# A change to a kernel

A Trainium2 kernel in raw Bass. Each change is traced through the code before it is run; then its result is given, and at the end why.

## The inputs

From the reference program:

~~~python
kernel_name = 'mk_flamingo_gated_d1_seqx_r4_4848b8'
~~~

The reference program's inputs, by name, type and shape:

~~~text
x: float32 [16, 112, 512]
ctx_2048: float32 [16, 375, 512]
mask_BxS2_ik0: int32 [16, 375]
g_xattn: float32 [1]
g_ffn: float32 [1]
L0_xattn_Wq: float32 [512, 512]
L0_xattn_bq: float32 [512]
L0_xattn_Wk: float32 [512, 512]
L0_xattn_bk: float32 [512]
L0_xattn_Wv: float32 [512, 512]
L0_xattn_bv: float32 [512]
L0_xattn_Wo: float32 [512, 512]
L0_xattn_bo: float32 [512]
L0_xattn_ln_gamma: float32 [512]
L0_xattn_ln_beta: float32 [512]
L0_xattn_residual_scale: float32 []
L0_ffn_lut: float32 [16]
L0_ffn_gate_idx: int32 [1376, 512]
L0_ffn_up_idx: int32 [1376, 512]
L0_ffn_down_idx: int32 [512, 1376]
~~~

## The kernel

This version passes the check below. Parts that the changes do not touch are left out, as marked.

~~~python
from contextlib import ExitStack
import concourse.bass as bass
from concourse import mybir
B, S, T, H, NH = 16, 112, 375, 512, 16
INTER = 1376
P = 128
HD = H // NH
KT = H // P
HG = P // HD
NG = NH // HG
TT = 3
TP = T // TT
TE = T + 1
ROWS = B * S
CB = 4
NC = B // CB
CH = CB * S
GC = HG * S
JT = -(-INTER // P)
JW = [min(P, INTER - j * P) for j in range(JT)]
JCOL = [j * (2 * KT * P + H) for j in range(JT)]
WCOLS = JCOL[-1] + 2 * KT * JW[-1] + H
LP = 448
LB = 2
LW = LB * LP
LREST = WCOLS - B * LW
PRE = [min(LW, LREST - i * LW) for i in range(-(-LREST // LW))]
LPRE = sum(-(-w // LP) for w in PRE)
PER_M = -(-LPRE * 8 // (NC * KT))
LUT = 16
NPAIR = LUT // 2
MASK_BITS = 14
EPS_LN = 1e-5
EPS_PROBS = 1e-8
SCORE_SCALE = HD ** -0.5
CLIP_HI = float(2.718281828459045 ** 50.0)
CLIP_LO = float(2.718281828459045 ** -50.0)
RES_MAX = 0.3
def flamingo_kernel(nc, ins, out_t):
    fp32, fp32r, bf16 = mybir.dt.float32, mybir.dt.float32r, mybir.dt.bfloat16
    i32, u16 = mybir.dt.int32, mybir.dt.uint16
    ALU = mybir.AluOpType
    ACT = mybir.ActivationFunctionType
    def need(engine, sem, value):
        if isinstance(value, int) and value <= 0:
            return
        assert isinstance(value, int) or value.min_val > 0
        engine.wait_ge(sem, value)
# ... lines 49 to 51 left out
    q_dram = nc.dram_tensor("q_parts", (P, 2, NG, ROWS), fp32, kind="Internal").ap()
    w_dram = nc.dram_tensor("w_parts", (P, 2, WCOLS), fp32, kind="Internal").ap()
    xn_dram = nc.dram_tensor("xn_parts", (P, 2, KT, ROWS), fp32, kind="Internal").ap()
    x1_dram = nc.dram_tensor("x1_rows_t", (P, KT, ROWS), fp32, kind="Internal").ap()
    top = ExitStack()
    with top:
        def sb(stack, name, shape, dt=fp32):
            return stack.enter_context(nc.sbuf_tensor(name, shape, dt))
        def ps(stack, name, shape, dt=fp32):
            return stack.enter_context(nc.psum_tensor(name, shape, dt))
        def sem(name):
            return top.enter_context(nc.semaphore(name))
# ... lines 64 to 69 left out
        lut = sb(top, "lut", [P, LUT])
        lut_step = sb(top, "lut_step", [P, NPAIR])
        gates = sb(top, "gates", [P, 2])
        tanh_g = sb(top, "tanh_g", [P, 2])
# ... lines 74 to 86 left out
        idx = sb(att, "idx", [P, LW], i32)
# ... lines 88 to 107 left out
        c_mask = sem("c_mask")
        c_w = [sem(f"c_w{i}") for i in range(2)]
        c_x = [sem(f"c_x{i}") for i in range(2)]
        c_idx = sem("c_idx")
        c_ident = sem("c_ident")
        neg_half_set = sem("neg_half_set")
        tanh_done = sem("tanh_done")
        consts_done = sem("consts_done")
# ... lines 116 to 132 left out
        bits_done = sem("bits_done")
# ... lines 134 to 139 left out
        w_stored = [sem(f"w_stored{i}") for i in range(2)]
        def lookup_masks(dve, r, n, width):
            need(dve, pair_done, NPAIR * n)
            low = idx[:].bitcast(u16)[:, 0:2 * width:2]
            nc.vector.tensor_scalar(bit0[:, 0:width], low, 1, None, ALU.bitwise_and).then_inc(bits_done, 1)
            nc.vector.tensor_scalar(pair_id[:, 0:width], low, MASK_BITS, None, ALU.bitwise_and).then_inc(bits_done, 1)
            need(dve, picked, 7 * n)
            dve.wait_ge(bits_done, 2 * r + 2)
            for j in range(1, NPAIR):
                nc.vector.tensor_scalar(pair_mask[:, j, 0:width], pair_id[:, 0:width], float(2 * j), None,
                                        ALU.is_equal).then_inc(masks_done, 1)
# ... lines 151 to 169 left out
        def lookup_hi(act, r, n, k, width):
            act.wait_ge(picked, 7 * (n + 1))
            need(act, w_stored[k], 32 * r)
            nc.scalar.activation(w_hi[k][:, 0:width], w_val[k][:, 0:width], ACT.Copy).then_inc(w_hi_done, 1)
        def lookup_lo(pool, n, k, width):
            pool.wait_ge(w_hi_done, n + 1)
            nc.gpsimd.tensor_tensor(w_lo[k][:, 0:width], w_val[k][:, 0:width], w_hi[k][:, 0:width],
                                    ALU.subtract).then_inc(w_lo_done, 1)
        def lookup_store(sp, n, k, width, col):
            sp.wait_ge(w_lo_done, n + 1)
            sp.dma_start(w_dram[:, 0, bass.ds(col, width)], w_hi[k][:, 0:width].bitcast(fp32))\
                .then_inc(w_stored[k], 16)
            sp.dma_start(w_dram[:, 1, bass.ds(col, width)], w_lo[k][:, 0:width].bitcast(fp32))\
                .then_inc(w_stored[k], 16)
        pre_pieces, col = [], B * LW
        for r, total in enumerate(PRE):
            for k in range(-(-total // LP)):
                pre_pieces.append((r, len(pre_pieces), k, min(LP, total - k * LP), col))
                col += pre_pieces[-1][3]
        assert len(pre_pieces) == LPRE and all(-(-w // LP) == LB for w in PRE)
        N_CONST = 11
        pre_steps = [(r, n, k, w, j) for r, n, k, w, _ in pre_pieces for j in range(NPAIR)]
        hs_banks = score_ps + pv_ps
        with nc.Block() as block:
            @block.sync
            def _(sp):
                sp.dma_start(xq[0][:], ins["x4"][0]).then_inc(c_x[0], 16)
                sp.dma_start(stage[0][:], ins["wq"]).then_inc(c_w[0], 16)
                sp.dma_start(idx[:, 0:PRE[0]], ins["idx"][:, B * LW:B * LW + PRE[0]]).then_inc(c_idx, 16)
                sp.dma_start(xq[1][:], ins["x4"][1]).then_inc(c_x[1], 16)
                for tile, name in ((bq, "bq"), (bk, "bk"), (bv, "bv"), (bo, "bo"), (gamma, "gamma"), (beta, "beta"),
                                   (lut, "lut")):
# ... lines 202 to 207 left out
                sp.wait_ge(wq_lo, 1)
                sp.dma_start(stage[0][:], ins["wv"]).then_inc(c_w[0], 16)
                sp.wait_ge(hs_done, CB)
                sp.dma_start(xq[0][:], ins["x4"][2]).then_inc(c_x[0], 16)
                stores = iter(pre_pieces)
                stored = [0]
                def store_next():
                    lookup_store(sp, *next(stores)[1:])
                for c in range(NC):
                    for m in range(KT):
                        sp.wait_ge(q_lo, KT * c + m + 1)
# ... lines 219 to 223 left out
                        if m == 3 and c == 0:
                            sp.wait_ge(hs_done, 2 * CB)
                            sp.dma_start(xq[1][:], ins["x4"][3]).then_inc(c_x[1], 16)
                        if m == 3 and c < len(PRE) - 1:
                            sp.wait_ge(bits_done, 2 * (c + 1))
                            sp.dma_start(idx[:, 0:PRE[c + 1]], ins["idx"][:, (B + c + 1) * LW:(B + c + 1) * LW + PRE[c + 1]])\
                                .then_inc(c_idx, 16)
                        done = ((KT * c + m) * PER_M - NPAIR + 1) // NPAIR
                        while done > stored[0] and stored[0] < LPRE:
                            store_next()
                            stored[0] += 1
                while stored[0] < LPRE:
                    store_next()
                    stored[0] += 1
                for i in range(2):
                    sp.wait_ge(q_stored[i], 16 * NC * KT // 2)
            @block.gpsimd
            def _(pool):
# ... lines 242 to 258 left out
                def split_lo(i, dst):
                    pool.wait_ge(wsplit_hi, i + 1)
                    nc.gpsimd.tensor_tensor(dst[1][:], stage[i % 2][:], dst[0][:], ALU.subtract).then_inc(w_lo_pool, 1)
                low = iter(pre_pieces)
                normalise(0)
                normalise(1)
                split_lo(1, wk)
                normalise(2)
                for _ in range(1):
                    _, n, k, width, _ = next(low)
                    lookup_lo(pool, n, k, width)
                split_lo(2, wv)
                _, n, k, width, _ = next(low)
                lookup_lo(pool, n, k, width)
                normalise(3)
                split_lo(3, wo)
                for _, n, k, width, _ in low:
                    lookup_lo(pool, n, k, width)
            @block.scalar
            def _(act):
                def split_hi(i, dst):
                    act.wait_ge(c_w[i % 2], 16 * (i // 2 + 1))
                    nc.scalar.activation(dst[0][:], stage[i % 2][:], ACT.Copy).then_inc(wsplit_hi, 1)
                def hs_high(c):
                    for k in range(KT):
                        act.wait_ge(hs_tr, KT * c + k + 1)
                        if k == 0:
                            need(act, q_mm, KT * (c - 1))
                        nc.scalar.activation(hs_t[c % 2][0][:, k, :], hs_banks[k][:, 0:CH], ACT.Copy).then_inc(hs_hi, 1)
                steps = iter(pre_steps)
                def look(count):
                    for _ in range(count):
                        step = next(steps, None)
                        if step:
                            lookup_pair(act, *step)
                            if step[4] == NPAIR - 2 and step[1] > 0:
                                lookup_hi(act, *pre_pieces[step[1] - 1][:4])
                split_hi(0, wq)
                act.wait_ge(c_const, 16 * N_CONST)
                nc.scalar.activation(tanh_g[:], gates[:], ACT.Tanh).then_inc(tanh_done, 1)
                nc.scalar.activation(bv_p[0][:], bv[:].unsqueeze(2).broadcast_to([P, KT, S]), ACT.Copy).then_inc(bv_split, 1)
                hs_high(0)
                split_hi(1, wk)
                act.wait_ge(consts_done, 1)
                for c in range(NC):
                    for m in range(KT):
                        if m == 2 and c + 1 < NC:
                            hs_high(c + 1)
                        act.wait_ge(q_mm, KT * c + m + 1)
                        need(act, q_stored[m % 2], 16 * ((KT * c + m) // 2))
                        nc.scalar.activation(q_out[:, m % 2, 0, :], work[m % 2][:, 0:CH], ACT.Identity,
                                             bias=bq[:, m:m + 1]).then_inc(q_hi, 1)
                        look(PER_M)
                    if c < 2:
                        split_hi(c + 2, (wv, wo)[c])
                look(len(pre_steps))
                lookup_hi(act, *pre_pieces[-1][:4])
            @block.vector
            def _(dve):
                def stats(c):
                    dve.wait_ge(c_x[c % 2], 16 * (c // 2 + 1))
                    for i in range(CB):
                        nc.vector.bn_stats(qstats[:, i, :], xq[c % 2][:, i, :]).then_inc(q_stats, 1)
                    dve.wait_ge(q_stats, 2 * CB * c + CB)
                    need(dve, hs_done, CB * c)
                    for i in range(CB):
                        nc.vector.bn_aggr(qmv[:, i, :], qstats[:, i, :]).then_inc(q_stats, 1)
                def hs_low(c):
                    for k in range(KT):
                        dve.wait_ge(hs_hi, KT * c + k + 1)
                        nc.vector.tensor_tensor(hs_t[c % 2][1][:, k, :], hs_banks[k][:, 0:CH], hs_t[c % 2][0][:, k, :],
                                                ALU.subtract).then_inc(hs_lo, 1)
                def masks(r):
                    dve.wait_ge(c_idx, 16 * (r + 1))
                    lookup_masks(dve, r, LB * r, PRE[r])
                steps = iter(pre_steps)
                def look(count):
                    for _ in range(count):
                        r, n, k, width, j = next(steps, (0, 0, 0, 0, 0))
                        if j > 0:
                            lookup_pick(dve, r, n, k, width, j)
                        if j == NPAIR - 1 and k == LB - 1 and r + 1 < len(PRE):
                            masks(r + 1)
                stats(0)
                dve.wait_ge(wsplit_hi, 1)
                nc.vector.tensor_tensor(wq[1][:], stage[0][:], wq[0][:], ALU.subtract).then_inc(wq_lo, 1)
                hs_low(0)
                stats(1)
                dve.wait_ge(c_const, 16 * N_CONST)
                nc.vector.tensor_tensor(lut_step[:], lut[:, 1:LUT:2], lut[:, 0:LUT:2], ALU.subtract).then_inc(consts_done, 1)
                masks(0)
                nc.vector.tensor_scalar(res[:, 0:1], res[:, 0:1], 0.0, RES_MAX, ALU.max, ALU.min).then_inc(cap_done, 1)
                dve.wait_ge(tanh_done, 1)
                nc.vector.tensor_scalar(gamma[:], gamma[:], tanh_g[:, 0:1], None, ALU.mult).then_inc(cap_done, 1)
                nc.vector.tensor_scalar(beta[:], beta[:], tanh_g[:, 0:1], None, ALU.mult).then_inc(cap_done, 1)
                dve.wait_ge(cap_done, 1)
# ... lines 355 to 361 left out
                for c in range(NC):
                    for m in range(KT):
                        if m == 2 and c + 1 < NC:
                            hs_low(c + 1)
                        dve.wait_ge(q_hi, KT * c + m + 1)
                        nc.vector.scalar_tensor_tensor(q_out[:, m % 2, 1, :], work[m % 2][:, 0:CH], bq[:, m:m + 1],
                                                       q_out[:, m % 2, 0, :], ALU.add, ALU.subtract).then_inc(q_lo, 1)
                        look(PER_M)
                        if m == 2 and c + 2 < NC:
                            stats(c + 2)
                look(len(pre_steps))
                dve.wait_ge(bo_mm, 1)
                nc.vector.tensor_tensor(bo[0:S, :], work[0][0:S, :], bo[0:S, :], ALU.add).then_inc(cap_done, 1)
            @block.tensor
            def _(pe):
# ... lines 377 to 459 left out
            return pv_ps[half][row:row + HD, 0:4 * S].rearrange("p (g u s) -> p g u s", g=2, u=2)[:, :, u, :]
        LN = 7
        LNP = 7
        R0 = len(PRE)
        N0 = LPRE
        def live(b):
            return not isinstance(b, int) or 0 <= b < B
        def all_iterations(engine, iteration):
            for b in range(-1, 3):
                iteration(b, b % 2)
            with engine.Fori(3, B - 4, 2) as i:
                iteration(i, 1)
                iteration(i + 1, 0)
            for b in range(B - 3, B + 2):
                iteration(b, b % 2)
        with nc.Block() as block:
# ... lines 476 to 591 left out
            def _(act):
                def split_ctx(n, s):
                    act.wait_ge(ctx_loaded, 16 * (n + 1))
                    need(act, v_mm, TT * (n - 1))
                    nc.scalar.activation(ctx_t[s][0][:, :, 0:T], ctx_in[:], ACT.Copy).then_inc(ctx_hi, 1)
# ... lines 597 to 634 left out
                def x1_copy(b):
                    act.wait_ge(x1_tr, b + 1)
                    nc.scalar.activation(x1_t[:], work[1][:, 0:KT * S].rearrange("p (k s) -> p k s", k=KT),
                                         ACT.Copy).then_inc(x1_copied, 1)
                def iteration(b, s):
                    steps = iter([(R0 + b, N0 + LB * b + k, k, LP, j) for k in range(LB) for j in range(NPAIR)])
                    def ex(g, t):
                        if live(b):
                            exp(b, g, t)
                    def look():
                        if live(b):
                            lookup_pair(act, *next(steps))
# ... lines 647 to 649 left out
                    def va(t):
                        if live(b + 1):
                            value(b + 1, 1 - s, t)
                    ex(0, 0); look(); ex(0, 1)
                    if live(b - 1):
                        lookup_hi(act, R0 + b - 1, N0 + LB * (b - 1) + 1, 1, LP)
                    kh(0); look(); ex(0, 2)
                    if live(b - 1):
                        sums(b - 1, 1)
# ... lines 659 to 673 left out
                        x1_copy(b - 2)
                    look(); va(1)
                    if live(b):
                        lookup_hi(act, R0 + b, N0 + LB * b, 0, LP)
                    look(); look(); va(2)
                split_ctx(0, 0)
                all_iterations(act, iteration)
            @block.vector
            def _(dve):
# ... lines 683 to 736 left out
                def xn_low(b):
                    dve.wait_ge(xn_hi, b + 1)
                    nc.vector.tensor_tensor(xn_p[:, 1, :, :], work[1][:, 0:KT * S].rearrange("p (k s) -> p k s", k=KT),
                                            xn_p[:, 0, :, :], ALU.subtract).then_inc(xn_lo, 1)
                def iteration(b, s):
                    steps = iter([(R0 + b, N0 + LB * b + k, k, LP, j) for k in range(LB) for j in range(1, NPAIR)])
                    def cl(g, t):
                        if live(b):
                            clip(b, g, t)
# ... lines 746 to 748 left out
                    def look():
                        if live(b):
                            lookup_pick(dve, *next(steps))
                    def lns(b, *ks):
                        if live(b):
                            for k in ks:
                                ln(b, k)
# ... lines 756 to 769 left out
                        next_masks(b + 1)
                def next_masks(b):
                    dve.wait_ge(idx_loaded, 16 * (b + 1))
                    lookup_masks(dve, R0 + b, N0 + LB * b, LW)
                all_iterations(dve, iteration)
            @block.gpsimd
            def _(pool):
                def split_ctx(n, s):
                    pool.wait_ge(ctx_hi, n + 1)
                    nc.gpsimd.tensor_tensor(ctx_t[s][1][:, :, 0:T], ctx_in[:], ctx_t[s][0][:, :, 0:T], ALU.subtract)\
                        .then_inc(ctx_lo, 1)
# ... lines 781 to 784 left out
                def att_low(b):
                    pool.wait_ge(att_hi, b + 1)
                    nc.gpsimd.tensor_tensor(att_p[1][:], att_t[:], att_p[0][:], ALU.subtract).then_inc(att_lo, 1)
# ... lines 788 to 816 left out
                def iteration(b, s):
                    def lns(b, *ks):
                        if live(b):
                            for k in ks:
                                ln(b, k)
                    if live(b - 1):
                        lookup_lo(pool, N0 + LB * (b - 1) + 1, 1, LP)
                    lns(b - 2, 3, 4)
                    if live(b - 1):
                        att_low(b - 1)
                        add_beta(b - 1, 1 - s)
                    lns(b - 2, 5, 6)
                    if live(b + 2):
                        split_ctx(b + 2, s)
                    if live(b):
                        lookup_lo(pool, N0 + LB * b, 0, LP)
                    lns(b - 1, 0, 1, 2)
                split_ctx(0, 0)
                all_iterations(pool, iteration)
            @block.sync
            def _(sp):
                def load_ctx(n):
                    need(sp, ctx_lo, n)
                    sp.dma_start(ctx_in[:], ins["ctx"][n]).then_inc(ctx_loaded, 16)
                def load_q(b):
                    need(sp, scores_done, TT * NG * b)
                    for j in range(HG):
                        sp.dma_start(q_blk[j * HD:(j + 1) * HD, :, :, j * S:(j + 1) * S].bitcast(fp32),
                                     q_dram[j * HD:(j + 1) * HD, :, :, bass.ds(b * S, S)]).then_inc(q_loaded, 16)
                def load_x(b, s):
                    need(sp, xb_done, b - 1)
                    sp.dma_start(xr[s][:], ins["x"][bass.ds(b * S, S), :]).then_inc(x_loaded[s], 16)
                def load_idx(b):
                    sp.wait_ge(bits_done, 2 * (R0 + b))
                    sp.dma_start(idx[:], ins["idx"][:, bass.ds(b * LW, LW)]).then_inc(idx_loaded, 16)
                def store_rows(b):
                    sp.wait_ge(xn_lo, b + 1)
                    sp.dma_start(xn_dram[:, :, :, bass.ds(b * S, S)].rearrange("p a k s -> p (a k) s"),
                                 xn_p[:].rearrange("p a k s -> p (a k) s").bitcast(fp32)).then_inc(rows_stored, 16)
                    sp.wait_ge(x1_copied, b + 1)
                    sp.dma_start(x1_dram[:, :, bass.ds(b * S, S)], x1_t[:]).then_inc(rows_stored, 16)
                def iteration(b, s):
                    if live(b + 3):
                        load_ctx(b + 3)
                    if live(b - 1):
                        lookup_store(sp, N0 + LB * (b - 1) + 1, 1, LP, (b - 1) * LW + LP)
                    if live(b + 1) and live(b):
                        load_idx(b + 1)
                        load_q(b + 1)
                        load_x(b + 1, 1 - s)
                    if live(b - 2):
                        store_rows(b - 2)
                    if live(b):
                        lookup_store(sp, N0 + LB * b, 0, LP, b * LW)
                load_ctx(0)
                sp.wait_ge(zeroed, 7)
                load_q(0)
                load_idx(0)
                load_x(0, 0)
                load_ctx(1)
                all_iterations(sp, iteration)
                for k in range(LB):
                    sp.wait_ge(w_stored[k], 32 * (R0 + B))
                sp.wait_ge(rows_stored, 32 * B)
        att.close()
        ffn = ExitStack()
        wf = [sb(ffn, f"wf{i}", [P, WCOLS], fp32r) for i in range(2)]
        xf = [sb(ffn, f"xf{s}", [P, 2, KT, CH], fp32r) for s in range(2)]
        x1f = [sb(ffn, f"x1f{s}", [P, KT, CH]) for s in range(2)]
        silu = [sb(ffn, f"silu{s}", [P, CH]) for s in range(2)]
        hid = [sb(ffn, f"hid{s}", [P, CH]) for s in range(2)]
        hid_p = [[sb(ffn, f"hid_p{s}{i}", [P, CH], fp32r) for i in range(2)] for s in range(2)]
        wf_loaded = [sem(f"wf_loaded{j}") for j in range(JT)]
        xf_loaded = [sem(f"xf_loaded{s}") for s in range(2)]
        gate_mm = sem("gate_mm")
        up_mm = sem("up_mm")
        silu_done = sem("silu_done")
        hid_done = sem("hid_done")
        hid_hi = sem("hid_hi")
        hid_lo = sem("hid_lo")
        down_mm = sem("down_mm")
        down_all = sem("down_all")
        y_done = sem("y_done")
        y_stored = [sem(f"y_stored{s}") for s in range(2)]
        gate_ps, up_ps = work, score_ps
        acc = pv_ps + pair_ps
        PARTS = ((0, 0), (0, 1), (1, 0))
        FREE = 2
        def gate_w(a, j, k):
            return wf[a][:, JCOL[j] + k * JW[j]:JCOL[j] + (k + 1) * JW[j]]
        def up_w(a, j, k):
# ... lines 908 to 911 left out
        with nc.Block() as block:
            @block.sync
            def _(sp):
                def load_rows(c, s):
                    sp.dma_start(xf[s][:].rearrange("p a k s -> p (a k) s").bitcast(fp32),
                                 xn_dram[:, :, :, bass.ds(c * CH, CH)].rearrange("p a k s -> p (a k) s"))\
                        .then_inc(xf_loaded[s], 16)
                    sp.dma_start(x1f[s][:], x1_dram[:, :, bass.ds(c * CH, CH)]).then_inc(xf_loaded[s], 16)
                load_rows(0, 0)
                for j in range(JT):
                    end = JCOL[j + 1] if j + 1 < JT else WCOLS
                    for a in range(2):
                        sp.dma_start(wf[a][:, JCOL[j]:end].bitcast(fp32), w_dram[:, a, JCOL[j]:end]).then_inc(wf_loaded[j], 16)
                    if j == 1:
                        load_rows(1, 1)
                for c in range(NC):
                    s = c % 2
                    sp.wait_ge(y_done, KT * (c + 2))
                    sp.dma_start(out_t[:, :, c * CH:(c + 1) * CH].rearrange("k p s -> p k s"), x1f[s][:])\
                        .then_inc(y_stored[s], 16)
                    if c + 2 < NC:
                        sp.wait_ge(y_stored[s], 16 * (c // 2 + 1))
                        load_rows(c + 2, s)
                for s in range(2):
                    sp.wait_ge(y_stored[s], 16 * NC // 2)
            @block.tensor
            def _(pe):
                def up_units(c, s, j):
                    w = JW[j]
                    if j == 0:
                        pe.wait_ge(xf_loaded[s], 16 * (c + 2 - s))
                    pe.wait_ge(wf_loaded[j], 32)
                    for name, bank, wts, n_of, free, at in (
                            ("gate", gate_ps, gate_w, gate_mm, silu_done, JT * c + j - (j > 0) + FREE),
                            ("up", up_ps, up_w, up_mm, hid_done, JT * c + j - (j > 0) + FREE)):
# ... lines 947 to 962 left out
                def chunk(c, s):
                    for j in range(JT):
                        up_units(c, s, j)
                        if j > 0:
                            down_units(c, s, j - 1)
                    down_units(c, s, JT - 1)
# ... lines 969 to 973 left out
            def _(act):
                def silu_of(c, j):
                    w = JW[j]
                    act.wait_ge(gate_mm, JT * c + j + 1)
                    act.wait_ge(hid_done, JT * c + j - (j > 0) + FREE)
                    nc.scalar.activation(silu[j % 2][0:w, :], gate_ps[j % 2][0:w, 0:CH], ACT.Silu).then_inc(silu_done, 1)
                def high_of(c, j):
                    w = JW[j]
                    act.wait_ge(hid_done, JT * c + j + 1 + FREE)
                    act.wait_ge(down_mm, JT * c + j - (j > 0) + FREE)
                    nc.scalar.activation(hid_p[j % 2][0][0:w, :], hid[j % 2][0:w, :], ACT.Copy).then_inc(hid_hi, 1)
                act.sem_inc(silu_done, FREE)
                with act.Fori(0, NC, 1) as c:
                    for j in range(JT):
                        silu_of(c, j)
                        high_of(c, j)
            @block.vector
            def _(dve):
                def chunk(c, s):
                    for j in range(JT):
                        w = JW[j]
                        dve.wait_ge(silu_done, JT * c + j + 1 + FREE)
                        dve.wait_ge(up_mm, JT * c + j + 1)
                        dve.wait_ge(hid_lo, JT * c + j - (j > 0) + FREE)
                        nc.vector.tensor_tensor(hid[j % 2][0:w, :], silu[j % 2][0:w, :], up_ps[j % 2][0:w, 0:CH],
                                                ALU.mult).then_inc(hid_done, 1)
                        dve.wait_ge(hid_hi, JT * c + j + 1)
                        nc.vector.tensor_tensor(hid_p[j % 2][1][0:w, :], hid[j % 2][0:w, :], hid_p[j % 2][0][0:w, :],
                                                ALU.subtract).then_inc(hid_lo, 1)
                    dve.wait_ge(down_mm, JT * (c + 1) + FREE)
                    for m in range(KT):
                        nc.vector.scalar_tensor_tensor(x1f[s][:, m, :], acc[m][:, 0:CH], tanh_g[:, 1:2], x1f[s][:, m, :],
                                                       ALU.mult, ALU.add).then_inc(y_done, 1)
                dve.sem_inc(hid_done, FREE)
                dve.sem_inc(hid_lo, FREE)
                dve.sem_inc(y_done, KT)
                with dve.Fori(0, NC - 1, 2) as c:
                    chunk(c, 0)
                    chunk(c + 1, 1)
        ffn.close()
def kernel(**inputs):
    import numpy as np
# ... lines 1016 to 1058 left out
    ins = {n: nc.dram_tensor(f"in_{n}", v.shape, mb.dt.from_np(v.dtype), kind="ExternalInput").ap()
           for n, v in arrays.items()}
    out_t = nc.dram_tensor("out_t", (KT, P, ROWS), mb.dt.float32, kind="ExternalOutput").ap()
# ... lines 1062 to 1066 left out
~~~

## The check

Each version is built for the chip and then run in the instruction-level simulator with its race detector on. The run must end, and the outputs must be finite and agree with the reference within bounds. A version can fail by a data race, a semaphore race, a deadlock, NaN or inf, wrong values, a read of memory that it has not written, or a refusal by the build. The simulator fills memory that was never written with NaN and refuses most reads of bytes that still belong to an earlier tile. The race detector takes semaphore waits and drains, with what follows from them, as order. Queue order serves between TensorE's matmuls and transposes, except in the row-tile case below; on another engine it does not order a compute instruction's write after an earlier compute instruction's read, whatever the distance. It also counts as data races, when nothing orders them, two engines on one PSUM bank and 32-partition quadrant, reads included; two matmuls from different row tiles of one tiling mode into one bank and quadrant; and two Pool instructions in which different Q7 cores both read or both write the same 16 partitions, the cores being counted from each operand's start partition. A wait on an engine's compute instruction covers its earlier compute instructions. Most reads of SBUF or PSUM bytes last written under another tensor's name are refused, padding included.

## Change 1, to the kernel above

~~~diff
--- before.py
+++ after.py
@@ -20,13 +20,13 @@
 JW = [min(P, INTER - j * P) for j in range(JT)]
 JCOL = [j * (2 * KT * P + H) for j in range(JT)]
 WCOLS = JCOL[-1] + 2 * KT * JW[-1] + H
-LP = 448
+LATE = 2
+LATE_COL = JCOL[JT - LATE]
 LB = 2
+LP = LATE_COL // (B * LB)
 LW = LB * LP
-LREST = WCOLS - B * LW
-PRE = [min(LW, LREST - i * LW) for i in range(-(-LREST // LW))]
-LPRE = sum(-(-w // LP) for w in PRE)
-PER_M = -(-LPRE * 8 // (NC * KT))
+assert LW * B == LATE_COL
+LATE_PIECES = [(n, LATE_COL + n * LP, min(LP, WCOLS - LATE_COL - n * LP)) for n in range(-(-(WCOLS - LATE_COL) // LP))]
 LUT = 16
 NPAIR = LUT // 2
 MASK_BITS = 14
@@ -108,7 +108,6 @@
         c_mask = sem("c_mask")
         c_w = [sem(f"c_w{i}") for i in range(2)]
         c_x = [sem(f"c_x{i}") for i in range(2)]
-        c_idx = sem("c_idx")
         c_ident = sem("c_ident")
         neg_half_set = sem("neg_half_set")
         tanh_done = sem("tanh_done")
@@ -181,21 +180,13 @@
                 .then_inc(w_stored[k], 16)
             sp.dma_start(w_dram[:, 1, bass.ds(col, width)], w_lo[k][:, 0:width].bitcast(fp32))\
                 .then_inc(w_stored[k], 16)
-        pre_pieces, col = [], B * LW
-        for r, total in enumerate(PRE):
-            for k in range(-(-total // LP)):
-                pre_pieces.append((r, len(pre_pieces), k, min(LP, total - k * LP), col))
-                col += pre_pieces[-1][3]
-        assert len(pre_pieces) == LPRE and all(-(-w // LP) == LB for w in PRE)
         N_CONST = 11
-        pre_steps = [(r, n, k, w, j) for r, n, k, w, _ in pre_pieces for j in range(NPAIR)]
         hs_banks = score_ps + pv_ps
         with nc.Block() as block:
             @block.sync
             def _(sp):
                 sp.dma_start(xq[0][:], ins["x4"][0]).then_inc(c_x[0], 16)
                 sp.dma_start(stage[0][:], ins["wq"]).then_inc(c_w[0], 16)
-                sp.dma_start(idx[:, 0:PRE[0]], ins["idx"][:, B * LW:B * LW + PRE[0]]).then_inc(c_idx, 16)
                 sp.dma_start(xq[1][:], ins["x4"][1]).then_inc(c_x[1], 16)
                 for tile, name in ((bq, "bq"), (bk, "bk"), (bv, "bv"), (bo, "bo"), (gamma, "gamma"), (beta, "beta"),
                                    (lut, "lut")):
@@ -209,10 +200,6 @@
                 sp.dma_start(stage[0][:], ins["wv"]).then_inc(c_w[0], 16)
                 sp.wait_ge(hs_done, CB)
                 sp.dma_start(xq[0][:], ins["x4"][2]).then_inc(c_x[0], 16)
-                stores = iter(pre_pieces)
-                stored = [0]
-                def store_next():
-                    lookup_store(sp, *next(stores)[1:])
                 for c in range(NC):
                     for m in range(KT):
                         sp.wait_ge(q_lo, KT * c + m + 1)
@@ -224,17 +211,6 @@
                         if m == 3 and c == 0:
                             sp.wait_ge(hs_done, 2 * CB)
                             sp.dma_start(xq[1][:], ins["x4"][3]).then_inc(c_x[1], 16)
-                        if m == 3 and c < len(PRE) - 1:
-                            sp.wait_ge(bits_done, 2 * (c + 1))
-                            sp.dma_start(idx[:, 0:PRE[c + 1]], ins["idx"][:, (B + c + 1) * LW:(B + c + 1) * LW + PRE[c + 1]])\
-                                .then_inc(c_idx, 16)
-                        done = ((KT * c + m) * PER_M - NPAIR + 1) // NPAIR
-                        while done > stored[0] and stored[0] < LPRE:
-                            store_next()
-                            stored[0] += 1
-                while stored[0] < LPRE:
-                    store_next()
-                    stored[0] += 1
                 for i in range(2):
                     sp.wait_ge(q_stored[i], 16 * NC * KT // 2)
             @block.gpsimd
@@ -259,21 +235,13 @@
                 def split_lo(i, dst):
                     pool.wait_ge(wsplit_hi, i + 1)
                     nc.gpsimd.tensor_tensor(dst[1][:], stage[i % 2][:], dst[0][:], ALU.subtract).then_inc(w_lo_pool, 1)
-                low = iter(pre_pieces)
                 normalise(0)
                 normalise(1)
                 split_lo(1, wk)
                 normalise(2)
-                for _ in range(1):
-                    _, n, k, width, _ = next(low)
-                    lookup_lo(pool, n, k, width)
                 split_lo(2, wv)
-                _, n, k, width, _ = next(low)
-                lookup_lo(pool, n, k, width)
                 normalise(3)
                 split_lo(3, wo)
-                for _, n, k, width, _ in low:
-                    lookup_lo(pool, n, k, width)
             @block.scalar
             def _(act):
                 def split_hi(i, dst):
@@ -285,21 +253,12 @@
                         if k == 0:
                             need(act, q_mm, KT * (c - 1))
                         nc.scalar.activation(hs_t[c % 2][0][:, k, :], hs_banks[k][:, 0:CH], ACT.Copy).then_inc(hs_hi, 1)
-                steps = iter(pre_steps)
-                def look(count):
-                    for _ in range(count):
-                        step = next(steps, None)
-                        if step:
-                            lookup_pair(act, *step)
-                            if step[4] == NPAIR - 2 and step[1] > 0:
-                                lookup_hi(act, *pre_pieces[step[1] - 1][:4])
                 split_hi(0, wq)
                 act.wait_ge(c_const, 16 * N_CONST)
                 nc.scalar.activation(tanh_g[:], gates[:], ACT.Tanh).then_inc(tanh_done, 1)
                 nc.scalar.activation(bv_p[0][:], bv[:].unsqueeze(2).broadcast_to([P, KT, S]), ACT.Copy).then_inc(bv_split, 1)
                 hs_high(0)
                 split_hi(1, wk)
-                act.wait_ge(consts_done, 1)
                 for c in range(NC):
                     for m in range(KT):
                         if m == 2 and c + 1 < NC:
@@ -308,11 +267,8 @@
                         need(act, q_stored[m % 2], 16 * ((KT * c + m) // 2))
                         nc.scalar.activation(q_out[:, m % 2, 0, :], work[m % 2][:, 0:CH], ACT.Identity,
                                              bias=bq[:, m:m + 1]).then_inc(q_hi, 1)
-                        look(PER_M)
                     if c < 2:
                         split_hi(c + 2, (wv, wo)[c])
-                look(len(pre_steps))
-                lookup_hi(act, *pre_pieces[-1][:4])
             @block.vector
             def _(dve):
                 def stats(c):
@@ -328,17 +284,6 @@
                         dve.wait_ge(hs_hi, KT * c + k + 1)
                         nc.vector.tensor_tensor(hs_t[c % 2][1][:, k, :], hs_banks[k][:, 0:CH], hs_t[c % 2][0][:, k, :],
                                                 ALU.subtract).then_inc(hs_lo, 1)
-                def masks(r):
-                    dve.wait_ge(c_idx, 16 * (r + 1))
-                    lookup_masks(dve, r, LB * r, PRE[r])
-                steps = iter(pre_steps)
-                def look(count):
-                    for _ in range(count):
-                        r, n, k, width, j = next(steps, (0, 0, 0, 0, 0))
-                        if j > 0:
-                            lookup_pick(dve, r, n, k, width, j)
-                        if j == NPAIR - 1 and k == LB - 1 and r + 1 < len(PRE):
-                            masks(r + 1)
                 stats(0)
                 dve.wait_ge(wsplit_hi, 1)
                 nc.vector.tensor_tensor(wq[1][:], stage[0][:], wq[0][:], ALU.subtract).then_inc(wq_lo, 1)
@@ -346,7 +291,6 @@
                 stats(1)
                 dve.wait_ge(c_const, 16 * N_CONST)
                 nc.vector.tensor_tensor(lut_step[:], lut[:, 1:LUT:2], lut[:, 0:LUT:2], ALU.subtract).then_inc(consts_done, 1)
-                masks(0)
                 nc.vector.tensor_scalar(res[:, 0:1], res[:, 0:1], 0.0, RES_MAX, ALU.max, ALU.min).then_inc(cap_done, 1)
                 dve.wait_ge(tanh_done, 1)
                 nc.vector.tensor_scalar(gamma[:], gamma[:], tanh_g[:, 0:1], None, ALU.mult).then_inc(cap_done, 1)
@@ -366,10 +310,8 @@
                         dve.wait_ge(q_hi, KT * c + m + 1)
                         nc.vector.scalar_tensor_tensor(q_out[:, m % 2, 1, :], work[m % 2][:, 0:CH], bq[:, m:m + 1],
                                                        q_out[:, m % 2, 0, :], ALU.add, ALU.subtract).then_inc(q_lo, 1)
-                        look(PER_M)
                         if m == 2 and c + 2 < NC:
                             stats(c + 2)
-                look(len(pre_steps))
                 dve.wait_ge(bo_mm, 1)
                 nc.vector.tensor_tensor(bo[0:S, :], work[0][0:S, :], bo[0:S, :], ALU.add).then_inc(cap_done, 1)
             @block.tensor
@@ -460,8 +402,6 @@
             return pv_ps[half][row:row + HD, 0:4 * S].rearrange("p (g u s) -> p g u s", g=2, u=2)[:, :, u, :]
         LN = 7
         LNP = 7
-        R0 = len(PRE)
-        N0 = LPRE
         def live(b):
             return not isinstance(b, int) or 0 <= b < B
         def all_iterations(engine, iteration):
@@ -637,7 +577,7 @@
                     nc.scalar.activation(x1_t[:], work[1][:, 0:KT * S].rearrange("p (k s) -> p k s", k=KT),
                                          ACT.Copy).then_inc(x1_copied, 1)
                 def iteration(b, s):
-                    steps = iter([(R0 + b, N0 + LB * b + k, k, LP, j) for k in range(LB) for j in range(NPAIR)])
+                    steps = iter([(b, LB * b + k, k, LP, j) for k in range(LB) for j in range(NPAIR)])
                     def ex(g, t):
                         if live(b):
                             exp(b, g, t)
@@ -652,7 +592,7 @@
                             value(b + 1, 1 - s, t)
                     ex(0, 0); look(); ex(0, 1)
                     if live(b - 1):
-                        lookup_hi(act, R0 + b - 1, N0 + LB * (b - 1) + 1, 1, LP)
+                        lookup_hi(act, b - 1, LB * (b - 1) + 1, 1, LP)
                     kh(0); look(); ex(0, 2)
                     if live(b - 1):
                         sums(b - 1, 1)
@@ -674,7 +614,7 @@
                         x1_copy(b - 2)
                     look(); va(1)
                     if live(b):
-                        lookup_hi(act, R0 + b, N0 + LB * b, 0, LP)
+                        lookup_hi(act, b, LB * b, 0, LP)
                     look(); look(); va(2)
                 split_ctx(0, 0)
                 all_iterations(act, iteration)
@@ -739,7 +679,7 @@
                     nc.vector.tensor_tensor(xn_p[:, 1, :, :], work[1][:, 0:KT * S].rearrange("p (k s) -> p k s", k=KT),
                                             xn_p[:, 0, :, :], ALU.subtract).then_inc(xn_lo, 1)
                 def iteration(b, s):
-                    steps = iter([(R0 + b, N0 + LB * b + k, k, LP, j) for k in range(LB) for j in range(1, NPAIR)])
+                    steps = iter([(b, LB * b + k, k, LP, j) for k in range(LB) for j in range(1, NPAIR)])
                     def cl(g, t):
                         if live(b):
                             clip(b, g, t)
@@ -770,7 +710,7 @@
                         next_masks(b + 1)
                 def next_masks(b):
                     dve.wait_ge(idx_loaded, 16 * (b + 1))
-                    lookup_masks(dve, R0 + b, N0 + LB * b, LW)
+                    lookup_masks(dve, b, LB * b, LW)
                 all_iterations(dve, iteration)
             @block.gpsimd
             def _(pool):
@@ -820,7 +760,7 @@
                             for k in ks:
                                 ln(b, k)
                     if live(b - 1):
-                        lookup_lo(pool, N0 + LB * (b - 1) + 1, 1, LP)
+                        lookup_lo(pool, LB * (b - 1) + 1, 1, LP)
                     lns(b - 2, 3, 4)
                     if live(b - 1):
                         att_low(b - 1)
@@ -829,7 +769,7 @@
                     if live(b + 2):
                         split_ctx(b + 2, s)
                     if live(b):
-                        lookup_lo(pool, N0 + LB * b, 0, LP)
+                        lookup_lo(pool, LB * b, 0, LP)
                     lns(b - 1, 0, 1, 2)
                 split_ctx(0, 0)
                 all_iterations(pool, iteration)
@@ -847,7 +787,7 @@
                     need(sp, xb_done, b - 1)
                     sp.dma_start(xr[s][:], ins["x"][bass.ds(b * S, S), :]).then_inc(x_loaded[s], 16)
                 def load_idx(b):
-                    sp.wait_ge(bits_done, 2 * (R0 + b))
+                    sp.wait_ge(bits_done, 2 * (b))
                     sp.dma_start(idx[:], ins["idx"][:, bass.ds(b * LW, LW)]).then_inc(idx_loaded, 16)
                 def store_rows(b):
                     sp.wait_ge(xn_lo, b + 1)
@@ -859,7 +799,7 @@
                     if live(b + 3):
                         load_ctx(b + 3)
                     if live(b - 1):
-                        lookup_store(sp, N0 + LB * (b - 1) + 1, 1, LP, (b - 1) * LW + LP)
+                        lookup_store(sp, LB * (b - 1) + 1, 1, LP, (b - 1) * LW + LP)
                     if live(b + 1) and live(b):
                         load_idx(b + 1)
                         load_q(b + 1)
@@ -867,7 +807,7 @@
                     if live(b - 2):
                         store_rows(b - 2)
                     if live(b):
-                        lookup_store(sp, N0 + LB * b, 0, LP, b * LW)
+                        lookup_store(sp, LB * b, 0, LP, b * LW)
                 load_ctx(0)
                 sp.wait_ge(zeroed, 7)
                 load_q(0)
@@ -876,21 +816,34 @@
                 load_ctx(1)
                 all_iterations(sp, iteration)
                 for k in range(LB):
-                    sp.wait_ge(w_stored[k], 32 * (R0 + B))
+                    sp.wait_ge(w_stored[k], 32 * (B))
                 sp.wait_ge(rows_stored, 32 * B)
         att.close()
         ffn = ExitStack()
         wf = [sb(ffn, f"wf{i}", [P, WCOLS], fp32r) for i in range(2)]
         xf = [sb(ffn, f"xf{s}", [P, 2, KT, CH], fp32r) for s in range(2)]
-        x1f = [sb(ffn, f"x1f{s}", [P, KT, CH]) for s in range(2)]
+        x1f = sb(ffn, "x1f", [P, 2, KT, CH])
         silu = [sb(ffn, f"silu{s}", [P, CH]) for s in range(2)]
         hid = [sb(ffn, f"hid{s}", [P, CH]) for s in range(2)]
         hid_p = [[sb(ffn, f"hid_p{s}{i}", [P, CH], fp32r) for i in range(2)] for s in range(2)]
-        wf_loaded = [sem(f"wf_loaded{j}") for j in range(JT)]
+        idx2 = [sb(ffn, f"idx2{i}", [P, LP], i32) for i in range(2)]
+        bit0_2 = sb(ffn, "bit0_2", [P, LP], u16)
+        pair_id2 = sb(ffn, "pair_id2", [P, LP], u16)
+        pair_mask2 = sb(ffn, "pair_mask2", [P, NPAIR - 1, LP], u16)
+        pair_val = [sb(ffn, f"pair_val{i}", [P, LP]) for i in range(2)]
+        w_val2 = sb(ffn, "w_val2", [P, LP])
+        wf_loaded = [sem(f"wf_loaded{j}") for j in range(JT - LATE)]
         xf_loaded = [sem(f"xf_loaded{s}") for s in range(2)]
         gate_mm = sem("gate_mm")
         up_mm = sem("up_mm")
         silu_done = sem("silu_done")
+        late_idx = [sem(f"late_idx{i}") for i in range(2)]
+        late_bits = sem("late_bits")
+        late_masks = sem("late_masks")
+        late_pair = sem("late_pair")
+        late_picked = sem("late_picked")
+        late_hi = sem("late_hi")
+        late_lo = sem("late_lo")
         hid_done = sem("hid_done")
         hid_hi = sem("hid_hi")
         hid_lo = sem("hid_lo")
@@ -901,6 +854,7 @@
         gate_ps, up_ps = work, score_ps
         acc = pv_ps + pair_ps
         PARTS = ((0, 0), (0, 1), (1, 0))
+        LATE_RATE = 4
         FREE = 2
         def gate_w(a, j, k):
             return wf[a][:, JCOL[j] + k * JW[j]:JCOL[j] + (k + 1) * JW[j]]
@@ -916,18 +870,25 @@
                     sp.dma_start(xf[s][:].rearrange("p a k s -> p (a k) s").bitcast(fp32),
                                  xn_dram[:, :, :, bass.ds(c * CH, CH)].rearrange("p a k s -> p (a k) s"))\
                         .then_inc(xf_loaded[s], 16)
-                    sp.dma_start(x1f[s][:], x1_dram[:, :, bass.ds(c * CH, CH)]).then_inc(xf_loaded[s], 16)
+                    sp.dma_start(x1f[:, s, :, :], x1_dram[:, :, bass.ds(c * CH, CH)]).then_inc(xf_loaded[s], 16)
+                def load_idx(n, col, width):
+                    sp.dma_start(idx2[n % 2][:, 0:width], ins["idx"][:, col:col + width]).then_inc(late_idx[n % 2], 16)
                 load_rows(0, 0)
-                for j in range(JT):
-                    end = JCOL[j + 1] if j + 1 < JT else WCOLS
+                for piece in LATE_PIECES[:2]:
+                    load_idx(*piece)
+                for j in range(JT - LATE):
+                    end = JCOL[j + 1]
                     for a in range(2):
                         sp.dma_start(wf[a][:, JCOL[j]:end].bitcast(fp32), w_dram[:, a, JCOL[j]:end]).then_inc(wf_loaded[j], 16)
                     if j == 1:
                         load_rows(1, 1)
+                for n, col, width in LATE_PIECES[2:]:
+                    sp.wait_ge(late_bits, 2 * (n - 1))
+                    load_idx(n, col, width)
                 for c in range(NC):
                     s = c % 2
                     sp.wait_ge(y_done, KT * (c + 2))
-                    sp.dma_start(out_t[:, :, c * CH:(c + 1) * CH].rearrange("k p s -> p k s"), x1f[s][:])\
+                    sp.dma_start(out_t[:, :, c * CH:(c + 1) * CH].rearrange("k p s -> p k s"), x1f[:, s, :, :])\
                         .then_inc(y_stored[s], 16)
                     if c + 2 < NC:
                         sp.wait_ge(y_stored[s], 16 * (c // 2 + 1))
@@ -940,7 +901,11 @@
                     w = JW[j]
                     if j == 0:
                         pe.wait_ge(xf_loaded[s], 16 * (c + 2 - s))
-                    pe.wait_ge(wf_loaded[j], 32)
+                    if j < JT - LATE:
+                        pe.wait_ge(wf_loaded[j], 32)
+                    else:
+                        end = JCOL[j + 1] if j + 1 < JT else WCOLS
+                        pe.wait_ge(late_lo, -(-(end - LATE_COL) // LP))
                     for name, bank, wts, n_of, free, at in (
                             ("gate", gate_ps, gate_w, gate_mm, silu_done, JT * c + j - (j > 0) + FREE),
                             ("up", up_ps, up_w, up_mm, hid_done, JT * c + j - (j > 0) + FREE)):
@@ -982,34 +947,100 @@
                     act.wait_ge(hid_done, JT * c + j + 1 + FREE)
                     act.wait_ge(down_mm, JT * c + j - (j > 0) + FREE)
                     nc.scalar.activation(hid_p[j % 2][0][0:w, :], hid[j % 2][0:w, :], ACT.Copy).then_inc(hid_hi, 1)
+                def late_steps():
+                    for n, col, width in LATE_PIECES:
+                        for j in range(NPAIR):
+                            if j == 0:
+                                act.wait_ge(late_bits, 2 * n + 1)
+                                need(act, late_lo, n)
+                                out = w_val2
+                            else:
+                                need(act, late_picked, 7 * n + j - 2 - (j == 1))
+                                out = pair_val[j % 2]
+                            nc.scalar.activation(out[:, 0:width], bit0_2[:, 0:width], ACT.Identity,
+                                                 scale=lut_step[:, j:j + 1], bias=lut[:, 2 * j:2 * j + 1])\
+                                .then_inc(late_pair, 1)
+                            yield
+                        act.wait_ge(late_picked, 7 * (n + 1))
+                        nc.scalar.activation(wf[0][:, col:col + width], w_val2[:, 0:width], ACT.Copy).then_inc(late_hi, 1)
+                        yield
                 act.sem_inc(silu_done, FREE)
-                with act.Fori(0, NC, 1) as c:
+                late = late_steps()
+                for j in range(JT):
+                    for _ in range(LATE_RATE):
+                        next(late, None)
+                    silu_of(0, j)
+                    for _ in range(LATE_RATE):
+                        next(late, None)
+                    high_of(0, j)
+                with act.Fori(1, NC, 1) as c:
                     for j in range(JT):
                         silu_of(c, j)
                         high_of(c, j)
             @block.vector
             def _(dve):
-                def chunk(c, s):
-                    for j in range(JT):
-                        w = JW[j]
-                        dve.wait_ge(silu_done, JT * c + j + 1 + FREE)
-                        dve.wait_ge(up_mm, JT * c + j + 1)
-                        dve.wait_ge(hid_lo, JT * c + j - (j > 0) + FREE)
-                        nc.vector.tensor_tensor(hid[j % 2][0:w, :], silu[j % 2][0:w, :], up_ps[j % 2][0:w, 0:CH],
-                                                ALU.mult).then_inc(hid_done, 1)
-                        dve.wait_ge(hid_hi, JT * c + j + 1)
-                        nc.vector.tensor_tensor(hid_p[j % 2][1][0:w, :], hid[j % 2][0:w, :], hid_p[j % 2][0][0:w, :],
-                                                ALU.subtract).then_inc(hid_lo, 1)
+                def late_steps():
+                    for n, col, width in LATE_PIECES:
+                        dve.wait_ge(late_idx[n % 2], 16 * (n // 2 + 1))
+                        need(dve, late_pair, NPAIR * n)
+                        low = idx2[n % 2][:].bitcast(u16)[:, 0:2 * width:2]
+                        nc.vector.tensor_scalar(bit0_2[:, 0:width], low, 1, None, ALU.bitwise_and).then_inc(late_bits, 1)
+                        nc.vector.tensor_scalar(pair_id2[:, 0:width], low, MASK_BITS, None, ALU.bitwise_and)\
+                            .then_inc(late_bits, 1)
+                        yield
+                        dve.wait_ge(late_bits, 2 * n + 2)
+                        for j in range(1, NPAIR):
+                            nc.vector.tensor_scalar(pair_mask2[:, j - 1, 0:width], pair_id2[:, 0:width], float(2 * j),
+                                                    None, ALU.is_equal).then_inc(late_masks, 1)
+                        yield
+                        dve.wait_ge(late_masks, 7 * (n + 1))
+                        for j in range(1, NPAIR):
+                            if j > 1:
+                                dve.wait_ge(late_picked, 7 * n + j - 1)
+                            dve.wait_ge(late_pair, NPAIR * n + j + 1)
+                            nc.vector.copy_predicated(w_val2[:, 0:width], pair_mask2[:, j - 1, 0:width],
+                                                      pair_val[j % 2][:, 0:width]).then_inc(late_picked, 1)
+                            yield
+                def hidden(c, j):
+                    w = JW[j]
+                    dve.wait_ge(silu_done, JT * c + j + 1 + FREE)
+                    dve.wait_ge(up_mm, JT * c + j + 1)
+                    dve.wait_ge(hid_lo, JT * c + j - (j > 0) + FREE)
+                    nc.vector.tensor_tensor(hid[j % 2][0:w, :], silu[j % 2][0:w, :], up_ps[j % 2][0:w, 0:CH],
+                                            ALU.mult).then_inc(hid_done, 1)
+                def hidden_low(c, j):
+                    w = JW[j]
+                    dve.wait_ge(hid_hi, JT * c + j + 1)
+                    nc.vector.tensor_tensor(hid_p[j % 2][1][0:w, :], hid[j % 2][0:w, :], hid_p[j % 2][0][0:w, :],
+                                            ALU.subtract).then_inc(hid_lo, 1)
+                def output(c, s):
                     dve.wait_ge(down_mm, JT * (c + 1) + FREE)
                     for m in range(KT):
-                        nc.vector.scalar_tensor_tensor(x1f[s][:, m, :], acc[m][:, 0:CH], tanh_g[:, 1:2], x1f[s][:, m, :],
-                                                       ALU.mult, ALU.add).then_inc(y_done, 1)
+                        nc.vector.scalar_tensor_tensor(x1f[:, s, m, :], acc[m][:, 0:CH], tanh_g[:, 1:2],
+                                                       x1f[:, s, m, :], ALU.mult, ALU.add).then_inc(y_done, 1)
                 dve.sem_inc(hid_done, FREE)
                 dve.sem_inc(hid_lo, FREE)
                 dve.sem_inc(y_done, KT)
-                with dve.Fori(0, NC - 1, 2) as c:
-                    chunk(c, 0)
-                    chunk(c + 1, 1)
+                late = late_steps()
+                for j in range(JT):
+                    for _ in range(LATE_RATE):
+                        next(late, None)
+                    hidden(0, j)
+                    for _ in range(LATE_RATE):
+                        next(late, None)
+                    hidden_low(0, j)
+                output(0, 0)
+                with dve.Fori(1, NC, 1) as c:
+                    for j in range(JT):
+                        hidden(c, j)
+                        hidden_low(c, j)
+                    output(c, c % 2)
+            @block.gpsimd
+            def _(pool):
+                for n, col, width in LATE_PIECES:
+                    pool.wait_ge(late_hi, n + 1)
+                    nc.gpsimd.tensor_tensor(wf[1][:, col:col + width], w_val2[:, 0:width], wf[0][:, col:col + width],
+                                            ALU.subtract).then_inc(late_lo, 1)
         ffn.close()
 def kernel(**inputs):
     import numpy as np
~~~

### Trace

**Step 1, the diff in order.**
- Constants: `LATE`, `LATE_COL` and `LATE_PIECES` replace `PRE`, `LPRE` and `PER_M`; `LP` and `LW` are derived.
- First block: `c_idx`, the early idx loads, masks, picks, hi/lo splits and stores go, with ACT's `consts_done` wait.
- Attention block: the offsets `R0` and `N0` disappear from lookup calls and waits.
- FFN buffers: `x1f` becomes one tensor; `idx2`, `bit0_2`, `pair_id2`, `pair_mask2`, `pair_val`, `w_val2` and eight semaphores are added; `wf_loaded` shrinks.
- FFN SP: idx pieces are loaded; only stages 0..8 come from `w_dram`.
- FFN PE: the last two stages wait on `late_lo`.
- FFN ACT and DVE: generators interleave with peeled chunk 0, then `Fori(1, NC, 1)`; a Pool stream is added.

**Step 2, numbers.** KT=4 and JT=11. JCOL steps by 1536, so JCOL[9]=13824, JCOL[10]=15360, and WCOLS=15360+768+512=16640. LP=13824/32=432, LW=864, and 864·16=13824, so the assert holds. The late part has 2816 columns: six pieces of 432 and one of 224, ending at 16640. The column coverage is complete.

**Step 3, lost order in the first block.** Could a removed wait have been the only order for a same-engine write after read? On DVE, `stats(c)` rewrites `qstats`, which `bn_aggr` of c-1 reads. Before `stats(1)` comes `hs_low(0)`, waiting on `hs_hi`, which waits on `hs_tr`. The statistics-to-transpose link is in `normalise`, partly left out, but the `need(dve, hs_done, CB * c)` line shows it counts the same consumers. `stats(2)` follows `hs_low(1)`, and `stats(3)` follows `hs_low(2)`. ACT's bias `bq` is behind `c_const`, waited on before `tanh_g`. Its `q_out` rewrite waits on `q_stored`. The `consts_done` wait protected `lut_step`, which ACT now first uses in the next block. SP still ends on `q_stored`.

**Step 4, renumbered lookups.** Are the counts still equal? Bits add 2 per r, picks 7 per n, and stores 32 per r and k. All block-one increments vanished, so r=b and n=2b start at zero. `load_idx(0)` becomes a wait for 0, trivially met; `load_idx(b+1)` waits 2(b+1), b's bits. `lookup_hi` for b=0 passes 0 to `need` and returns; for b=3 in the register loop, `32*(b-1)` has minimum 64, satisfying the assert. The final wait is 32·16=512 per k, 16 trips of two DMAs of 16. Stored columns end at 13824, exactly where the FFN loads stop. `lookup_pair` and `lookup_pick` are partly left out, but n=0 was already their first call.

**Step 5, late buffers.**
- `idx2`: piece n=2 waits `late_bits` ≥ 2, piece 0's two reads; n=6 waits 10, piece 4's. DVE waits 16·(n//2+1) per slot, and a slot's next DMA starts only after the earlier one was consumed.
- `bit0_2`: rewritten after `late_pair` ≥ 8n, all ACT readers of n-1.
- `pair_id2`: its DVE readers are the masks of n-1, waited by `late_masks` ≥ 7n before the picks.
- `pair_mask2`: pick 7 of n-1 has no direct `late_picked` wait on DVE. However, masks of n wait `late_bits` ≥ 2n+2, whose instruction follows that pick on DVE; a wait on an engine's compute instruction covers its earlier compute instructions. Closed.
- `pair_val`: j=3 waits 7n+1, pick 1, the last reader of slot 1. For j=1 the wait is 7n-2, while slot 1's last reader is pick 7 of n-1, count 7n. ACT's preceding hi step waited `late_picked` ≥ 7n. For n=0 `need` skips it. Closed.
- `w_val2`: ACT's j=0 waits `late_lo` ≥ n; Pool's subtract waited for `late_hi`, so both its own read and ACT's are past. Pick 1 waits `late_pair` ≥ 8n+2, covering j=0 and j=1; later picks wait on their predecessor.

Each of these is written under its own name over `0:width` before being read. `lut` and `lut_step` live in `top`, so closing `att` does not free them.

**Step 6, weights in place.** ACT writes `wf[0]` from 13824 upward, DMA below it. Pool writes `wf[1]` after `late_hi`. PE's j=9 waits ceil(1536/432)=4 pieces, reaching 15552 ≥ 15360; j=10 waits 7. `late_lo` follows `late_hi` transitively. Outputs are fp32r-typed tiles. Pool touches only SBUF and all its operands start at partition 0, so the cores never cross.

**Step 7, interleaving and deadlock.** Both generators yield nine times per piece: ACT step 9n+j is pair j and 9n+8 is hi; DVE 9n is bits, 9n+1 masks, 9n+1+j pick j. Pick j at DVE step k needs ACT step k-1; ACT step k needs DVE step at most k (bits for pair 0, pick 7 for hi). That order is acyclic. Batches are four on both engines, with `silu_of`/`hidden` and `high_of`/`hidden_low` at the same positions. The 63 steps need 64 calls, finished before `high_of(0, 7)`; piece 3 ends at step 36, before `silu_of(0, 4)`. PE's stage 9 wait therefore cannot block its own supply. SP's last idx wait (10 bits) needs DVE step 36, which needs only stages 0..3, whose loads SP issued earlier. The output loop follows afterwards.

**Step 8, the `x1f` form.** `output(c, c % 2)` in a register loop indexes `x1f[:, s, m, :]` by an expression: c=1 gives slot 1, 2 gives 0, 3 gives 1, matching SP's `s = c % 2`. One tensor makes this an offset along the free dimension. Whether the builder accepts `%` on a loop value is unprinted behaviour. Reload of a slot still waits `y_stored`, and the store waits `y_done`. Hidden counts with c≥1 follow on from peeled chunk 0: 11 increments each.

**Step 9, space and semaphores.** FFN bytes per partition: wf 133120, xf 28672, x1f 14336, silu 3584, hid 3584, hid_p 7168; new: idx2 3456, bit0_2 864, pair_id2 864, masks 6048, pair_val 3456, w_val2 1728. The sum is 206880; the printed `top` tensors add 112, giving 206992. The Trainium skill's SBUF page puts usable space at about 208 KiB, leaving about 5,800 bytes. Other `top` tensors may be in the left-out lines, so the full total cannot be formed. Semaphores grow by a net five (eight added, three removed).

**Step 10, weighing.** No counted fault was found. The riskiest new access is rewriting `pair_mask2` after pick 7, closed by `dve.wait_ge(late_bits, 2 * n + 2)`; next is slot 1 of `pair_val`, closed by the hi step's `late_picked` wait. Residual doubt lies in build acceptance: `c % 2` and unprinted `top` bytes. The forecast is a pass.

Verdict before the run: it passes the check (chance of passing: 83 in 100).

### Result

The version passed the check.

## Why change 1 passed

A near version deadlocked:

~~~text
DeadlockException: Deadlock detected!
simulate(): machine quiescent with 35 timeline(s) still parked — deadlock:
  core 0 I-5795: parked on SemWait { wait: SyncWait { sync_type: semaphore, id: 185, ant_name: Some("late_bits"), wait_mode: sem_ge_imm, wait_value: Some(8), wait_reg: None }, receive_overhead_ns: 0 }
  core 0 I-5977: parked on SemWait { wait: SyncWait { sync_type: semaphore, id: 193, ant_name: Some("hid_lo"), wait_mode: sem_ge_reg, wait_value: None, wait_reg: Some("PE_tmp_5974") }, receive_overhead_ns: 29 }
[cut]
~~~

From that version to this one:

~~~diff
--- before.py
+++ after.py
@@ -855,5 +855,5 @@
         acc = pv_ps + pair_ps
         PARTS = ((0, 0), (0, 1), (1, 0))
-        LATE_RATE = 8
+        LATE_RATE = 4
         FREE = 2
         def gate_w(a, j, k):
@@ -971,4 +971,6 @@
                         next(late, None)
                     silu_of(0, j)
+                    for _ in range(LATE_RATE):
+                        next(late, None)
                     high_of(0, j)
                 with act.Fori(1, NC, 1) as c:
@@ -1025,5 +1027,6 @@
                         next(late, None)
                     hidden(0, j)
-                    next(late, None)
+                    for _ in range(LATE_RATE):
+                        next(late, None)
                     hidden_low(0, j)
                 output(0, 0)
~~~

The place most likely to break is the interleaving of the two `late_steps()` generators with chunk 0. With nine steps per piece, counted from 0, DVE step k needs ACT step k-1 for a pick, and ACT step k needs at most DVE step k. Here `for _ in range(LATE_RATE):` with 4 stands at matching places on both engines, before `silu_of`/`hidden` and before `high_of`/`hidden_low`, so each batch depends only on batches already reachable.

In the near version ACT took 8 steps per stage, all before `silu_of`. DVE took 8 before `hidden` and one more before `hidden_low`, so 9. By stage 2 ACT has issued steps 16 to 23 and goes on to `high_of(0, 2)`, which waits `hid_done` ≥ 5. DVE must do steps 18 to 25 before `hidden(0, 2)`. Step 25 is pick 6 of piece 2 and waits `late_pair` ≥ 23, which ACT step 24, behind `high_of`, would give. That closes a cycle.

The message fits: `late_bits` stops at 6, so the wait for 8 is likely SP's load of piece 5, and the parked `hid_lo` wait is likely a PE consequence. The part of it that is printed does not name the ACT and DVE pair. The rule comes from the code: each engine's stream is in order, and its waits must be reachable.

On a chip. No chip run of this version is shown, and a pass in the simulator leaves that open.

The trace in hindsight. The forecast was right. Step 7 decided it, deriving the step dependences and the matching batches. Two details in it are false: "needs only stages 0..3" should be stages 0 to 4, since step 36 lies in the batch after `hidden(0, 4)`, and "piece 3 ends at step 36" should be step 35 in its own numbering. Neither breaks the argument, as SP loads stages 0 to 8 before that wait, and step 35 still comes before `silu_of(0, 4)`. The pass settles step 8's doubt about `c % 2` and step 9's about unseen `top` bytes. Step 3 leaned on `normalise` and step 4 on `lookup_pair` and `lookup_pick`; their definitions are left out entirely, not partly as those steps say.

To carry over. When two engines interleave a shared multi-step chain with other mutually waiting work, count the chain steps each engine issues before every cross-engine wait; unequal rates can drift into a cycle only after a few trips.
